# A change to a kernel

A Trainium2 kernel in Tile. Each change is traced through the code before it is run; then its result is given, and at the end why.

## The inputs

From the reference program:

~~~python
kernel_name = 'mk_perceiver_d4_seqx_r4_ac1f24'
~~~

The reference program's inputs, by name, type and shape:

~~~text
x: float32 [16, 64, 256]
ctx_768: float32 [16, 1024, 192]
mask_BxS2_bk0: bool [16, 1024]
L0_xattn_Wq: float32 [256, 256]
L0_xattn_Wk: float32 [256, 192]
L0_xattn_Wv: float32 [256, 192]
L0_xattn_Wo: float32 [256, 256]
L0_attn_ln_w: float32 [256]
L0_attn_ln_b: float32 [256]
L0_attn_in_proj_w: float32 [1288, 256]
L0_attn_conv_w: float32 [768, 4]
L0_attn_conv_b: float32 [768]
L0_attn_dt_bias: float32 [8]
L0_attn_A_log: float32 [8]
L0_attn_D: float32 [8]
L0_attn_norm_w: float32 [512]
L0_attn_out_proj_w: float32 [256, 512]
L0_ffn_gate_w: float32 [8, 256]
L0_ffn_up_w: float32 [8, 256, 256]
L0_ffn_up_b: float32 [8, 256]
L0_ffn_down_w: float32 [8, 256, 256]
L0_ffn_down_b: float32 [8, 256]
L0_ffn_sh_up_w: float32 [256, 256]
L0_ffn_sh_up_b: float32 [256]
L0_ffn_sh_down_w: float32 [256, 256]
L0_ffn_sh_down_b: float32 [256]
L1_xattn_Wq: float32 [256, 512]
L1_xattn_Wk: float32 [192, 512]
L1_xattn_Wv: float32 [192, 512]
L1_xattn_Wo: float32 [512, 256]
L1_xattn_bo: float32 [256]
L1_attn_norm_w: float32 [256]
L1_attn_in_proj_w: float32 [1024, 256]
L1_attn_in_proj_b: float32 [1024]
L1_attn_conv_w: float32 [512, 512, 4]
L1_attn_conv_b: float32 [512]
L1_attn_out_proj_w: float32 [256, 512]
L1_attn_out_proj_b: float32 [256]
L1_attn_A_log: float32 [512, 16]
L1_attn_D_param: float32 [512]
L1_attn_dt: float32 [512]
L1_attn_B_param: float32 [512, 16]
L1_attn_C_param: float32 [512, 16]
L1_ffn_gate_w: float32 [8, 256]
L1_ffn_w1: float32 [8, 256, 1024]
L1_ffn_b1: float32 [8, 1024]
L1_ffn_w2: float32 [8, 1024, 256]
L1_ffn_b2: float32 [8, 256]
L2_xattn_Wq: float32 [256, 512]
L2_xattn_Wk: float32 [192, 512]
L2_xattn_Wv: float32 [192, 512]
L2_xattn_Wo: float32 [512, 256]
L2_xattn_bo: float32 [256]
L2_attn_in_proj_w: float32 [1024, 256]
L2_attn_conv_w: float32 [512, 1, 4]
L2_attn_conv_b: float32 [512]
L2_attn_x_proj_w: float32 [48, 512]
L2_attn_dt_proj_w: float32 [512, 16]
L2_attn_dt_proj_b: float32 [512]
L2_attn_A_log: float32 [512, 16]
L2_attn_D: float32 [512]
L2_attn_norm_w: float32 [512]
L2_attn_out_proj_w: float32 [256, 512]
L2_ffn_gate_w: float32 [8, 256]
L2_ffn_correction_bias: float32 [8]
L2_ffn_Wg: float32 [8, 256, 128]
L2_ffn_Wu: float32 [8, 256, 128]
L2_ffn_Wd: float32 [8, 128, 256]
L2_ffn_Wg_s: float32 [256, 128]
L2_ffn_Wu_s: float32 [256, 128]
L2_ffn_Wd_s: float32 [128, 256]
L3_xattn_ln_x_g: float32 [192]
L3_xattn_ln_x_b: float32 [192]
L3_xattn_ln_l_g: float32 [256]
L3_xattn_ln_l_b: float32 [256]
L3_xattn_qn_g: float32 [64]
L3_xattn_kn_g: float32 [64]
L3_xattn_Wq: float32 [256, 256]
L3_xattn_Wkv: float32 [512, 192]
L3_xattn_Wlkv: float32 [512, 256]
L3_xattn_Wo: float32 [256, 256]
L3_xattn_bo: float32 [256]
L3_attn_Wq: float32 [256, 256]
L3_attn_Wk: float32 [256, 256]
L3_attn_Wv: float32 [256, 256]
L3_attn_Wo: float32 [256, 256]
L3_ffn_wg: float32 [256, 8]
L3_ffn_w1: float32 [8, 256, 1024]
L3_ffn_b1: float32 [8, 1024]
L3_ffn_w2: float32 [8, 1024, 256]
L3_ffn_b2: float32 [8, 256]
~~~

## The kernel

This version passes the check below. Parts that the changes do not touch are left out, as marked.

~~~python
from contextlib import ExitStack
import concourse.bass as bass
import concourse.tile as tile
from concourse import bass_utils, mybir
from concourse._compat import with_exitstack
from concourse.masks import make_identity
F32 = mybir.dt.float32
U8 = mybir.dt.uint8
AF = mybir.ActivationFunctionType
ALU = mybir.AluOpType
AX = mybir.AxisListType
PSUM = bass.MemoryType.PSUM
P = 128
B, TQ, D = 16, 64, 256
N = B * TQ
NT = N // P
S, C = 1024, 192
C1 = C - P
NKC = S // P
class Table:
    def __init__(self, *entries):
        self.at, self.n = {}, 0
# ... lines 23 to 41 left out
def bc(ap, axis, n):
    ap = ap.unsqueeze(axis)
    shape = list(ap.shape)
    shape[axis] = n
    return ap.to_broadcast(shape)
class Queue:
    def __init__(self, then, engine):
        self.then, self.engine = then, engine
# ... lines 50 to 55 left out
class Net:
    def __init__(self, ctx, tc, a):
# ... lines 58 to 61 left out
        self.resid = ctx.enter_context(tc.tile_pool(name="resid", bufs=1))
        self.wpool = ctx.enter_context(tc.tile_pool(name="w", bufs=5))
        self.small = ctx.enter_context(tc.tile_pool(name="small", bufs=2))
# ... lines 65 to 85 left out
        self.rctx = self.resid.tile([P, B, NKC], F32, name="rctx")
# ... lines 87 to 123 left out
    def col(self, name, i=0, n=1, p=P):
        lo, hi = COLS.at[name]
        return self.pcol[:p, lo + i : lo + i + n]
# ... lines 127 to 131 left out
        row = pool.tile([P, D], F32, name="row")
# ... lines 133 to 144 left out
    def in_order(self, ins, engine="pe"):
# ... lines 146 to 154 left out
    def mm(self, out, lhsT, rhs, start=True, stop=True):
        self.in_order(self.nc.tensor.matmul(out, lhsT=lhsT, rhs=rhs, start=start, stop=stop))
    def tr(self, out, in_):
        self.in_order(self.nc.tensor.transpose(out, in_, self.ident))
    def copy(self, i, out, in_):
        if i % 2 == 0:
            self.nc.vector.tensor_copy(out, in_)
        else:
            self.nc.scalar.copy(out, in_)
# ... lines 164 to 169 left out
    def layernorm(self, dst, src, eps=1e-5, twice=None, then=None):
        nc = self.nc
        st = self.small.tile([P, NT, 6], F32, tag="st", name="st")
# ... lines 173 to 218 left out
        st = self.small.tile([P, NKC, 6], F32, tag="st", name="st")
# ... lines 220 to 224 left out
    def xattn_direct(self, L):
        nc, tc, a = self.nc, self.tc, self.a
        dve, act = self.queue("dve", nc.vector), self.queue("act", nc.scalar)
        H = 16
# ... lines 229 to 231 left out
        wo = self.w(a[f"{L}_Wo"].rearrange("(k p) n -> p k n", p=P), [P, 4, D], "wo")
        with ExitStack() as es:
            one = es.enter_context(tc.tile_pool(name=f"{L}one", bufs=1))
            two = es.enter_context(tc.tile_pool(name=f"{L}two", bufs=2))
            thr = es.enter_context(tc.tile_pool(name=f"{L}thr", bufs=2))
            ps_s = es.enter_context(tc.tile_pool(name=f"{L}ps_s", bufs=2, space=PSUM))
            ps_t = es.enter_context(tc.tile_pool(name=f"{L}ps_t", bufs=3, space=PSUM))
            ps_o = es.enter_context(tc.tile_pool(name=f"{L}ps_o", bufs=1, space=PSUM))
            own = one.tile([P, 2], F32, name="own")
# ... lines 241 to 281 left out
            ctxs, kTs, os_ = {}, {}, {}
            both = ps_o.tile([P, 2, 4, TQ], F32, name="o")
            def project(b, piece):
# ... lines 285 to 287 left out
                c0, c1 = ctxs[b]
# ... lines 289 to 302 left out
                else:
                    jh = piece - 2
# ... lines 305 to 309 left out
                    for i in range(2):
                        for n in range(2):
                            rows, jj = slice(n * 64, (n + 1) * 64), 2 * jh + i
# ... lines 313 to 330 left out
            def least(ps):
                nm = self.small.tile([P, 1], F32, tag="nm", name="nm", bufs=4)
                dve.tensor_reduce(nm, ps, AX.X, ALU.max, negate=True)
                return nm
            def exps(ps, nm):
                pr = thr.tile([P, S], F32, tag="pr", name="pr", bufs=4)
# ... lines 337 to 342 left out
            def transposes(dst, pr, jh, copy):
                pt = ps_t.tile([P, 512], F32, tag="t", name="pst")
                for j in range(4):
                    jj = jh * 4 + j
                    self.tr(pt[:, j * P : (j + 1) * P], pr[:, jj * P : (jj + 1) * P])
                copy(dst[:, jh * 4 : jh * 4 + 4, :], pt.rearrange("p (j q) -> p j q", q=P))
            def values(b, c, pT):
                o = both[:, b % 2]
                for j in range(NKC):
                    for h in range(4):
                        self.mm(
                            o[32 * h : 32 * h + 32, c, :],
                            vs[b % 2][:, j, 4 * c + h, :],
                            pT[:, j, h // 2, (h % 2) * TQ : (h % 2 + 1) * TQ],
                            j == 0,
                            j == NKC - 1,
                        )
            def keep(b):
                if b % 2 == 0:
                    os_[b // 2] = two.tile([P, 4, 2, TQ], F32, tag="oT", name="oT")
# ... lines 363 to 380 left out
            prs = [exps(pss[e], least(pss[e])) for e in range(2)]
# ... lines 382 to 386 left out
            for i, (b, c) in enumerate(steps):
# ... lines 388 to 392 left out
                pT = thr.tile([P, NKC, 2, P], F32, tag="pT", name="pT")
# ... lines 394 to 416 left out
                prs, last = nxt, (b, c, pT)
# ... lines 418 to 421 left out
    def xattn_folded(self, L):
        nc, tc, a = self.nc, self.tc, self.a
        dve, act = self.queue("dve", nc.vector), self.queue("act", nc.scalar)
        H, DK = 8, 64
# ... lines 426 to 428 left out
        wo = self.w(a[f"{L}_Wo"].rearrange("(k p) n -> p k n", p=P), [P, 4, D], "wo")
        G, G2 = 4, 2
        T, T2 = G * TQ, G2 * TQ
        with ExitStack() as es:
            one = es.enter_context(tc.tile_pool(name=f"{L}one", bufs=1))
            two = es.enter_context(tc.tile_pool(name=f"{L}two", bufs=2))
            thr = es.enter_context(tc.tile_pool(name=f"{L}thr", bufs=3))
            ps_s = es.enter_context(tc.tile_pool(name=f"{L}ps_s", bufs=5, space=PSUM))
            ps_t = es.enter_context(tc.tile_pool(name=f"{L}ps_t", bufs=1, space=PSUM))
            ps_o = es.enter_context(tc.tile_pool(name=f"{L}ps_o", bufs=1, space=PSUM))
            same = one.tile([P, 32], F32, name="same")
# ... lines 440 to 445 left out
            qws, qTs, ctxs, cxs, pTs, outs, ocs, oTs = ({} for _ in range(8))
# ... lines 447 to 490 left out
            def load(b):
# ... lines 492 to 500 left out
                cxs[b] = two.tile([P, NKC, C], F32, tag="cx", name="cx")
                nc.sync.dma_start(out=cxs[b], in_=a["ctxP"][b])
                pTs[b] = two.tile([P, NKC, 16, 32], F32, tag="pT", name="pT")
            def scores(b, h, between):
                if h == 0:
                    load(b)
                c0, c1 = ctxs[b]
# ... lines 508 to 528 left out
            def least(pss):
                nm = self.small.tile([P, 8], F32, tag="nm", name="nm", bufs=4)
# ... lines 531 to 543 left out
            def exps(pss, m):
                prs = [thr.tile([P, 4, 256], F32, tag="pr", name="pr", bufs=4) for _ in range(2)]
                sm = self.small.tile([P, 8], F32, tag="sm", name="sm", bufs=4)
                for i in range(8):
                    act.activation(
# ... lines 549 to 551 left out
                        bias=m[:, i : i + 1],
# ... lines 553 to 571 left out
            def values(b, js, cols=slice(0, 512)):
                if js[0] == 0 and cols.start == 0:
                    outs[b] = [ps_o.tile([P, 512], F32, tag="o0", name="o0"), None]
                for j in js:
                    pT = pTs[b][:, j].rearrange("p q x -> p (q x)")
                    self.mm(outs[b][0][:, cols], cxs[b][:, j, 0:P], pT[:, cols], j == 0, j == NKC - 1)
            def others(b, cols=slice(0, 512)):
                if cols.start == 0:
                    outs[b][1] = ps_o.tile([P, 512], F32, tag="o1", name="o1")
                for j in range(NKC):
                    rows = slice((j % 2) * 64, (j % 2 + 1) * 64)
                    pT = pTs[b][:, j].rearrange("p q x -> p (q x)")
                    self.mm(outs[b][1][rows, cols], cxs[b][:, j, P:C], pT[:, cols], j < 2, j >= NKC - 2)
            def keep(b):
                if b % G2 == 0:
                    ocs[b // G2] = one.tile([P, 2, H, T2], F32, tag="oc", name="oc")
# ... lines 588 to 590 left out
            def heads(g2):
                oc = ocs[g2]
                oT = oTs[0] = one.tile([P, 4, T2], F32, tag="oT", name="oT")
                ps = ps_t.tile([P, 4, T2], F32, tag="t", name="pso")
                for m in range(4):
                    for i in range(2):
                        for hh in range(2):
                            h = 2 * m + hh
                            self.mm(
                                ps[hh * DK : (hh + 1) * DK, m, :], wv[:, i, h * DK : (h + 1) * DK], oc[:, i, h, :], i == 0, i == 1
                            )
                act.copy(oT, ps)
# ... lines 603 to 623 left out
            for i, (b, h) in enumerate(steps):
                ahead = steps[i + 1] if i + 1 < len(steps) else None
                g, at = (i + 1) // 8, (i + 1) % 8
                prs, sm = now
# ... lines 628 to 679 left out
    def mamba2(self):
        nc, tc, a = self.nc, self.tc, self.a
        dve, act = self.queue("dve", nc.vector), self.queue("act", nc.scalar)
        L = "L0_attn"
        HD, NH, T = 64, 8, TQ
        w_in = a[f"{L}_in_proj_wT"].rearrange("(k p) n -> p k n", p=P)
        wdt = self.w(w_in[:, :, 1280:1288], [P, 2, 8], "wdt")
        wx = self.w(w_in[:, :, 512:1280], [P, 2, 768], "wx")
        wz = self.w(w_in[:, :, 0:512], [P, 2, 512], "wz")
        wo = self.w(a[f"{L}_out_proj_wT"].rearrange("(k p) n -> p k n", p=P), [P, 4, D], "wo")
        halves = [slice(0, 64), slice(64, 128)]
        with ExitStack() as es:
# ... lines 692 to 783 left out
            bias = bc(self.bcast(f"{L}_dt_bias"), 1, NT)
# ... lines 785 to 835 left out
            tile_ps = es.enter_context(tc.tile_pool(name=f"{L}ps", bufs=1, space=PSUM))
# ... lines 837 to 876 left out
            def output(t, yT):
                po = tile_ps.tile([P, 512], F32, tag="o", name="po", bufs=2)
# ... lines 879 to 897 left out
        L = "L1_attn"
# ... lines 899 to 934 left out
    def mamba_conv(self):
        nc, tc, a = self.nc, self.tc, self.a
        dve, act = self.queue("dve", nc.vector), self.queue("act", nc.scalar)
        L = "L1_attn"
        w_in = self.w(a[f"{L}_in_proj_wT"].rearrange("(k p) n -> p k n", p=P), [P, 2, 1024], "w_in")
        wc = [self.w(a[f"{L}_conv_wT"][c * P : (c + 1) * P], [P, 4, 512], f"wc{c}") for c in range(4)]
        wo = self.w(a[f"{L}_out_proj_wT"].rearrange("(k p) n -> p k n", p=P), [P, 4, D], "wo")
# ... lines 942 to 948 left out
            row = one.tile([P, D], F32, name="row")
# ... lines 950 to 1086 left out
    def out_proj(self, oT, wo, pool):
        nc = self.nc
        K = oT.shape[1]
        for t in range(NT):
            ps = pool.tile([P, 512], F32, tag="m", name="po")
            for c in range(K):
                self.mm(ps[:, :D], oT[:, c, t * P : (t + 1) * P], wo[:, c, :], c == 0, c == K - 1)
            nc.vector.tensor_tensor(self.X[:, t, :], self.X[:, t, :], ps[:, :D], ALU.add)
    def mamba1(self):
        nc, tc, a = self.nc, self.tc, self.a
        dve, act = self.queue("dve", nc.vector), self.queue("act", nc.scalar)
        L = "L2_attn"
# ... lines 1099 to 1101 left out
        wx = self.w(a[f"{L}_x_proj_wT"].rearrange("(k p) n -> p k n", p=P), [P, 4, 48], "wx")
        wdt = self.w(a[f"{L}_dt_proj_wT"], [NS, 512], "wdt")
        wo = self.w(a[f"{L}_out_proj_wT"].rearrange("(k p) n -> p k n", p=P), [P, 4, D], "wo")
        with ExitStack() as es:
            one = es.enter_context(tc.tile_pool(name=f"{L}one", bufs=1))
            dram = es.enter_context(tc.tile_pool(name=f"{L}dram", bufs=1, space=bass.MemoryType.DRAM))
            d_C = dram.tile([NS, N], F32, name="d_C")
            u = one.tile([P, 4, N], F32, name="u")
# ... lines 1110 to 1113 left out
            dl2 = one.tile([P, N], F32, name="dl2")
# ... lines 1115 to 1124 left out
            def project(c):
                ps = pss[c] = big.tile([P, N], F32, tag="b", name="psi")
# ... lines 1127 to 1135 left out
            def tap(c):
                accs[c] = two.tile([P, B, TQ], F32, tag="cacc", name="cacc")
                act.mul(accs[c].rearrange("p b t -> p (b t)"), pss[c], self.col(f"{L}_conv_w", 4 * c + 3))
            def taps(c):
                src = pss[c].rearrange("p (b t) -> p b t", t=TQ)
                for k in (2, 1, 0):
                    d = 3 - k
                    dve.scalar_tensor_tensor(
                        accs[c][:, :, d:],
                        src[:, :, : TQ - d],
                        self.col(f"{L}_conv_w", 4 * c + k),
# ... lines 1147 to 1150 left out
            def silu(c):
                act.activation(
                    u[:, c, :], accs[c].rearrange("p b t -> p (b t)"), AF.Silu, bias=self.col(f"{L}_conv_b", c)
# ... lines 1154 to 1159 left out
            xr = pone.tile([48, N], F32, name="xr")
            def low(c):
                for n in range(2):
                    cols = slice(n * 512, (n + 1) * 512)
                    self.mm(px[:48, cols], wx[:, c, :], u[:, c, cols], c == 0, c == 3)
# ... lines 1165 to 1173 left out
            for c in range(4):
                for ins in (
                    nc.gpsimd.tensor_scalar(wo[:, c, :], wo[:, c, :], self.col(f"{L}_norm_w", c), None, ALU.mult),
                    nc.gpsimd.tensor_scalar(dD[:, c, :], self.ident, self.col(f"{L}_D", c), None, ALU.mult),
# ... lines 1178 to 1191 left out
            px = big.tile([P, N], F32, tag="b", name="px")
# ... lines 1193 to 1203 left out
            dls = [xn[:, :N], xn[:, N:], dl2, self.xnT[:, 0, :]]
            es_, ws = (pone.tile([P, 4, N], F32, name=n) for n in ("es", "ws"))
            def step(c):
                ps = pss[c] = big.tile([P, N], F32, tag="b", name="psd")
                for n in range(2):
                    cols = slice(n * 512, (n + 1) * 512)
                    self.mm(ps[:, cols], wdt[:, c * P : (c + 1) * P], xr[:NS, cols])
            def exp(c):
                bias = self.col(f"{L}_dt_proj_b", c)
                act.activation(es_[:, c], pss[c], AF.Abs, bias=bias)
                act.activation(es_[:, c], es_[:, c], AF.Exp, scale=-1.0)
            def rest(c):
                bias = self.col(f"{L}_dt_proj_b", c)
                dve.tensor_scalar(dls[c], pss[c], bias, 0.0, ALU.add, ALU.max)
                dve.tensor_scalar(ws[:, c], es_[:, c], 1.0, None, ALU.add)
                dve.scalar_tensor_tensor(es_[:, c], ws[:, c], 1.0, es_[:, c], ALU.subtract, ALU.subtract)
                dve.tensor_tensor(dls[c], dls[c], es_[:, c], ALU.subtract)
# ... lines 1221 to 1256 left out
            for c in range(4):
                dve.tensor_tensor(dls[c], dls[c], ws[:, c], ALU.add)
                du = two.tile([P, N], F32, tag="du", name="du")
# ... lines 1260 to 1272 left out
            ps_b = es.enter_context(tc.tile_pool(name=f"{L}ps_b", bufs=4, space=PSUM))
            thr = es.enter_context(tc.tile_pool(name=f"{L}thr", bufs=3))
            self.set_order(True)
            dBs, dgs, cbs, hs, rss, sqs = {}, {}, {}, {}, {}, {}
            py = ps_y.tile([P, 4, 512], F32, name="py")
# ... lines 1278 to 1289 left out
            def scan(i, n):
                hf, g, c = units[i]
                ch = slice(c * P, (c + 1) * P)
                pb = ps_b.tile([P, TK], F32, tag="b", name="pb")
                for t in range(4):
                    at = pb[:, t * P : (t + 1) * P]
                    if n == 0:
                        self.tr(at, dBs[hf, g, t][:, ch])
                    else:
                        self.mm(at, duT[:, 4 * hf + t, ch], dgs[hf, g][:, t, :])
# ... lines 1300 to 1305 left out
            def add(i, n):
                hf, g, c = units[i]
                ch = slice(c * P, (c + 1) * P)
                last = g == NG - 1 and n == G - 1
                if g == 0 and n == 0:
                    for t in range(4):
                        tok = slice((4 * hf + t) * P, (4 * hf + t + 1) * P)
                        self.in_order(
                            nc.tensor.matmul(
                                py[:, t, ch],
# ... lines 1316 to 1322 left out
                for t in range(4):
                    self.in_order(
                        nc.tensor.matmul(
                            py[:, t, ch],
# ... lines 1327 to 1334 left out
                if last:
                    y = zs[:, 4 * hf : 4 * hf + 4, ch]
                    dve.tensor_tensor(y, py[:, :, ch], y, ALU.mult)
# ... lines 1338 to 1353 left out
            def output(hf, t):
                tt = 4 * hf + t
                po = ps_b.tile([P, 512], F32, tag="b", name="po")
                for c in range(4):
                    self.mm(po[:, :D], u[:, c, tt * P : (tt + 1) * P], wo[:, c, :], c == 0, c == 3)
                X = self.X[:, tt, :]
                dve.scalar_tensor_tensor(X, po[:, :D], rss[hf][:, t : t + 1], X, ALU.mult, ALU.add)
# ... lines 1361 to 1385 left out
    def rms(self, x, pool, heads, bufs=1):
        nc = self.nc
        sq = pool.tile([P, heads, 64], F32, tag="sq", name="sq", bufs=bufs)
        rn = self.small.tile([P, heads], F32, tag="rn", name="rn")
        p, j, h, _ = x.shape
# ... lines 1391 to 1393 left out
        nc.gpsimd.tensor_tensor(rn, rn, self.mhalf[:, :heads], ALU.pow)
        nc.vector.tensor_tensor(x, x, bc(rn.rearrange("p (j h) -> p j h", j=j), 3, 64), ALU.mult)
    def context_weights(self):
        nc, L = self.nc, "L3_xattn"
        self.x3 = ExitStack()
        own = self.x3.enter_context(self.tc.tile_pool(name=f"{L}ctx", bufs=1))
# ... lines 1400 to 1406 stand in the diff
            pb = pool.tile([P, 512], F32, tag="m", name="pbx")
            for k, n in enumerate((P, C1)):
                bk = own.tile([P, P], F32, name=f"bk{k}")
# ... lines 1410 to 1415 stand in the diff
            for k, n in enumerate((P, C1)):
                self.mm(pm, mean[:n], wx[:n, k, :], k == 0, k == 1)
            for k in range(2):
                nc.vector.tensor_tensor(wx[:, k, :], wx[:, k, :], pm, ALU.subtract)
        return finish
    def xattn3(self):
        nc, tc, a = self.nc, self.tc, self.a
        dve, act = self.queue("dve", nc.vector), self.queue("act", nc.scalar)
        L = "L3_xattn"
        H, KT = 4, NKC + 1
        KEYS = KT * P
        wq = self.w(a[f"{L}_WqT"].rearrange("(k p) n -> p k n", p=P), [P, 2, D], "wq")
        wl = self.w(a[f"{L}_WlkvT"].rearrange("(k p) n -> p k n", p=P), [P, 2, 512], "wl")
        wo = self.w(a[f"{L}_WoT"].rearrange("(k p) n -> p k n", p=P), [P, 2, D], "wo")
        with ExitStack() as es:
            one = es.enter_context(tc.tile_pool(name=f"{L}one", bufs=1))
            two = es.enter_context(tc.tile_pool(name=f"{L}two", bufs=2))
# ... lines 1433 to 1439 stand in the diff
            off = two.tile([B, S], F32, tag="pr", name="off")
            nc.vector.tensor_copy(off, mask8)
            nc.vector.tensor_scalar(off, off, 1.0, -1e30, ALU.subtract, ALU.mult)
            for n in range(2):
# ... lines 1444 to 1447 left out
            pad = one.tile([B // 2, 2, 64], F32, name="pad")
            for i, v in enumerate((0.0, 1e30)):
                nc.gpsimd.memset(pad[:, i, :], v)
            halves = d_off.rearrange("(b two) k -> two b k", two=2)
            for i in range(2):
                for hh in range(2):
                    nc.sync.dma_start(out=halves[i, :, S + hh * 64 : S + hh * 64 + 64], in_=pad[:, (i + hh) % 2, :])
            gain = one.tile([P, 1], F32, name="gain")
            nc.vector.tensor_scalar(
                gain, self.col(f"{L}_qn_g"), self.col(f"{L}_kn_g"), -(64**-0.5), ALU.mult, ALU.mult
            )
            row = one.tile([P, D], F32, name="row")
# ... lines 1460 to 1473 stand in the diff
                return x, n, sq
            def roots(x, n, sq):
                rn = self.small.tile([P, 2 * H], F32, tag="rnk", name="rnk", bufs=6)
                r = rn[:, : n * H]
                dve.tensor_reduce(r, sq[:, : n * H], AX.X, ALU.add)
                nc.gpsimd.tensor_scalar(r, r, 1.0 / 64, 1e-16, ALU.mult, ALU.max)
                nc.gpsimd.tensor_tensor(r, r, self.mhalf[:, : n * H], ALU.pow)
                return x, r.rearrange("p (j h) -> p j h", j=n)
            def scale(x, r):
                dve.tensor_tensor(x, x, bc(r, 3, 64), ALU.mult)
# ... lines 1484 to 1489 stand in the diff
                    nc.sync.dma_start(out=offs[b], in_=d_off[b : b + 1, :].to_broadcast([P, KEYS]))
            def latents(b):
                own = slice(b % 2 * 64, b % 2 * 64 + 64)
                if b % 2 == 0:
                    pl = mid.tile([P, 512], F32, tag="m", name="pkl")
                    for k in range(2):
# ... lines 1496 to 1527 stand in the diff
            def pair(b, k, c):
                return kks[b % 2][:, k, 2 * c : 2 * c + 2, :].rearrange("p h d -> p (h d)")
            def keys_T(b, j, copy):
                if j == 0:
# ... lines 1532 to 1534 left out
                    for n in range(2):
                        turn(pt, 2 * c + n, pair(b, 2 * j + n, c))
                copy(st["kT"][:, :, 2 * j * P : 2 * j * P + 2 * P], pt.rearrange("p (c k) -> p c k", c=2))
            def latents_T(b):
                pt = mid.tile([P, 512], F32, tag="m", name="ptl")
# ... lines 1540 to 1550 stand in the diff
                    for r in range(2):
                        u, rows = (r ^ c) * 64, slice(r * 64, r * 64 + 64)
                        self.mm(pss[c][u : u + 64, : hi - lo], qb[rows, c, b, :], st["kT"][rows, c, lo:hi])
                return pss
            def least(b, pss, lo, hi, prs, nms, c):
                nm = self.small.tile([P, 1], F32, tag="nm3", name="nm3", bufs=12)
                dve.tensor_tensor_reduce(
# ... lines 1558 to 1584 stand in the diff
            rs = one.tile([P, NT], F32, name="rs")
            def norm(g):
                for t in range(4 * g, 4 * g + 4):
                    dve.bn_stats(stats[:, t, :], self.X[:, t, :])
                    dve.bn_aggr(mv[:, t, :], stats[:, t, :])
                ts = slice(4 * g, 4 * g + 4)
                self.rsqrt(rs[:, ts], mv[:, ts, 1], 1.0 + 1e-5, 1e-10, 4)
            def normed(g):
                for t in range(4 * g, 4 * g + 4):
                    dve.tensor_scalar(
                        self.xn[:, t, :], self.X[:, t, :], mv[:, t, 0:1], rs[:, t : t + 1], ALU.subtract, ALU.mult
                    )
            def norm_T(g):
                for c in range(2):
# ... lines 1599 to 1601 left out
                    dve.tensor_scalar(
                        self.xnT[:, c, g * 512 : (g + 1) * 512],
                        ps,
                        self.col(f"{L}_ln_l_g", c),
                        self.col(f"{L}_ln_l_b", c),
# ... lines 1607 to 1609 left out
            def queries(i):
# ... lines 1611 to 1617 left out
                q = two.tile([P, 2, H, 64], F32, tag="q", name="q")
                act.copy(q, ps.rearrange("p (t h d) -> p t h d", t=2, h=H))
# ... lines 1620 to 1653 left out
            keys_T(0, 2, act.copy)
            latents_T(0)
            late = roots(*late)
            scale(*late)
            norm(1)
# ... lines 1659 to 1669 stand in the diff
                keys_T(b, 3, act.copy)
                if more:
                    lat = latents(b + 1)
                    p0 = square(*project(b + 1, 0))
                    lat = square(*lat)
                psl = scores(b, S, KEYS)
                pss = scores(b, 512, S)
                for c in range(2):
                    least(b, psl, S, KEYS, prs, nms, c)
                    least(b, pss, 512, S, prs, nms, c)
# ... lines 1680 to 1685 stand in the diff
                    p1 = project(b + 1, 1)
                dve.reciprocal(sums[:, 1:2], sums[:, 1:2])
                if more:
                    p1 = square(*p1)
                act.mul(prs[1], prs[1], sums[:, 1:2])
# ... lines 1691 to 1699 left out
                    scale(*lat)
                    if b == 0:
                        norm_T(1)
                if 1 <= b <= 3:
                    q = roots(*q)
# ... lines 1705 to 1728 stand in the diff
                    queries_T(b, q[0])
                if b % 2 == 0 and b > 0:
# ... lines 1731 to 1739 stand in the diff
    def attn3(self):
        nc, tc, a = self.nc, self.tc, self.a
        dve, act = self.queue("dve", nc.vector), self.queue("act", nc.scalar)
        L = "L3_attn"
        H, HD = 16, 16
        wqk = self.wpool.tile([P, 2, 2, D], F32, tag="w", name="wqk")
        for i, n in enumerate(("Wq", "Wk")):
            nc.gpsimd.dma_start(out=wqk[:, :, i, :], in_=a[f"{L}_{n}"].rearrange("(k p) n -> p k n", p=P))
        wv = self.w(a[f"{L}_Wv"].rearrange("(k p) n -> p k n", p=P), [P, 2, D], "wv")
        wo = self.w(a[f"{L}_Wo"].rearrange("(k p) n -> p k n", p=P), [P, 2, D], "wo")
        with ExitStack() as es:
# ... lines 1751 to 1754 left out
            own = one.tile([P, 4], F32, name="own")
            nc.gpsimd.memset(own, 0.0)
            for h in range(4):
                nc.gpsimd.memset(own[32 * h : 32 * h + 32, h : h + 1], 1.0 / HD)
            augs, vs = [], []
            for i in range(2):
                aug = one.tile([P, 2 * H, 32], F32, name=f"aug{i}")
                nc.gpsimd.memset(aug, 0.0)
                augs.append(aug)
            for i in range(4):
                v = one.tile([P, H, HD + 1], F32, name=f"v{i}")
                nc.gpsimd.memset(v, 1.0)
                vs.append(v)
            w4 = wqk.rearrange("p k i (h d) -> p (k i h) d", d=HD)
            wm = one.tile([P, 4 * H], F32, name="wm")
            nc.vector.tensor_reduce(wm, w4, AX.X, ALU.add)
            nc.vector.tensor_scalar(wm, wm, 1.0 / HD, None, ALU.mult)
            nc.vector.tensor_tensor(w4, w4, bc(wm, 2, HD), ALU.subtract)
            self.norm_T(mid, "m")
            self.set_order(True)
            st = [{} for _ in range(NT)]
            def project(t):
                tok = slice(t * P, (t + 1) * P)
# ... lines 1778 to 1780 left out
                pv = mid.tile([P, 512], F32, tag="m", name="pv")
                for k in range(2):
                    self.mm(pv[:, :D], self.xnT[:, k, tok], wv[:, k, :], k == 0, k == 1)
                st[t]["p"] = ps, pv
            def keep(t):
                ps, pv = st[t].pop("p")
                ps3 = ps.rearrange("p (h d) -> p h d", d=HD)
                aug = augs[t % 2]
                sq = two.tile([P, 2 * H, HD], F32, tag="sq", name="sq")
                act.activation(sq, ps3, AF.Square, scale=float((HD - 1) ** -0.5))
                act.copy(aug[:, :, :HD], ps3)
                act.copy(vs[t % 4][:, :, :HD], pv[:, :D].rearrange("p (h d) -> p h d", d=HD))
                dve.tensor_reduce(aug[:, :, HD], sq, AX.X, ALU.add)
            def channels(t):
                pts = []
                for i in range(2):
                    pt = mid.tile([P, 4, P], F32, tag="m", name="pt")
                    for c in range(4):
                        h = i * H + 4 * c
                        self.tr(pt[:, c, :], augs[t % 2][:, h : h + 4, :].rearrange("p h d -> p (h d)"))
                    pts.append(pt)
# ... lines 1802 to 1805 left out
            def queries(t):
                qb = st[t]["qb"] = two.tile([P, 4, 2, 4, TQ], F32, tag="qb", name="qb")
                src = st[t].pop("t")[0].rearrange("p c (b q) -> p c b q", q=TQ)
                for h in range(2):
                    act.mul(qb[:, :, :, h, :], src, own[:, h : h + 1])
                for h in range(2, 4):
                    dve.tensor_scalar(qb[:, :, :, h, :], src, own[:, h : h + 1], None, ALU.mult)
            def scores(t):
                qb, ka = st[t].pop("qb"), st[t].pop("ka")
                ps = ps_s.tile([P, 8, 2, TQ], F32, tag="s", name="pss")
                for g in range(8):
                    c, h = divmod(2 * g, 4)
                    for b in range(2):
                        for hh in range(2):
                            r = slice(64 * hh, 64 * hh + 64)
                            self.mm(ps[r, g, b, :], qb[:, c, b, h + hh, :], ka[:, c, b * TQ : (b + 1) * TQ])
                pr = st[t]["pr"] = two.tile([P, 8, 2, TQ], F32, tag="pr", name="pr")
                mx = two.tile([P, 8, 2], F32, tag="mx", name="mx")
                dve.tensor_reduce(mx, ps, AX.X, ALU.max)
                dve.tensor_tensor(pr, ps, bc(mx, 3, TQ), ALU.subtract)
            def exps(t):
                act.activation(st[t]["pr"], st[t]["pr"], AF.Exp)
            def probs_T(t):
                pr = st[t].pop("pr")
                pT = st[t]["pT"] = two.tile([P, 8, 2, TQ], F32, tag="pT", name="pT")
                for i, copy in enumerate((act.copy, dve.tensor_copy)):
                    pt = mid.tile([P, 4, 2, TQ], F32, tag="m", name="ptp")
                    for g in range(4):
                        self.tr(
                            pt[:, g].rearrange("p h q -> p (h q)"), pr[:, 4 * i + g].rearrange("p b k -> p (b k)")
                        )
                    copy(pT[:, 4 * i : 4 * i + 4], pt)
            def values(t):
                pT, v = st[t].pop("pT"), vs[t % 4]
                o = mid.tile([P, 512], F32, tag="m", name="o")
                o3 = o[:, : H * (HD + 1)].rearrange("p (h d) -> p h d", h=H)
                for h in range(H):
                    for b in range(2):
                        r = slice(b * 64, (b + 1) * 64)
                        self.mm(o3[r, h, :], pT[r, h // 2, h % 2, :], v[r, h, :])
                ri = two.tile([P, H], F32, tag="ri", name="ri")
                dve.reciprocal(ri, o3[:, :, HD])
                on = st[t]["on"] = two.tile([P, H, HD], F32, tag="on", name="on")
                dve.tensor_tensor(on, o3[:, :, :HD], bc(ri, 2, HD), ALU.mult)
            def values_T(t):
# ... lines 1851 to 1854 left out
                st[t]["po"] = pt
            def keep_T(t):
                oT = st[t]["oT"] = two.tile([P, 2, P], F32, tag="oT", name="oT")
                dve.tensor_copy(oT, st[t].pop("po")[:, : 2 * P].rearrange("p (c q) -> p c q", c=2))
            def output(t):
                oT = st[t].pop("oT")
                py = mid.tile([P, 512], F32, tag="m", name="py")
                for c in range(2):
                    self.mm(py[:, :D], oT[:, c, :], wo[:, c, :], c == 0, c == 1)
# ... lines 1864 to 1871 left out
            for i in range(NT + 1):
# ... lines 1873 to 1875 left out
                if last:
                    values(i - 1)
# ... lines 1878 to 1890 left out
                if now:
                    probs_T(i)
# ... lines 1893 to 1897 left out
    def gate_logits(self, wg, pool, tag, dst):
        ps = pool.tile([P, 512], F32, tag=tag, name="pgate")
# ... lines 1900 to 1902 left out
        self.nc.vector.tensor_copy(dst, ps[:, : NT * 8].rearrange("p (t e) -> p t e", e=8))
    def softmax8(self, s):
# ... lines 1905 to 1907 left out
        nc.vector.tensor_tensor(s, s, bc(m, 2, 8), ALU.subtract)
# ... lines 1909 to 1918 left out
    def ranks(self, dst, s, n, pool):
# ... lines 1920 to 1922 left out
        other, own = bc(s, 2, n), bc(s, 3, n)
        nc.vector.tensor_tensor(gt, other, own, ALU.is_gt)
        nc.vector.tensor_tensor(eq, other, own, ALU.is_equal)
        nc.vector.tensor_tensor(eq, eq, bc(self.lt8[:, :n, :n], 1, NT), ALU.mult)
        nc.vector.tensor_tensor(gt, gt, eq, ALU.add)
        nc.vector.tensor_reduce(dst, gt, AX.X, ALU.add)
    def add_down_bias(self, comb, i, big, mid, pool, more=None):
        nc = self.nc
        pc = big.tile([P, N], F32, tag="b", name="pc")
        for t in range(NT):
            nc.tensor.transpose(pc[:8, t * P : (t + 1) * P], comb[:, t, :], self.ident)
        cT = pool.tile([9, N], F32, name="combT")
        nc.gpsimd.memset(cT, 1.0)
        nc.vector.tensor_copy(cT[:8], pc[:8, :])
        for t in range(NT):
            tok = slice(t * P, (t + 1) * P)
# ... lines 1939 to 1943 left out
    def experts(self, comb, hidden, act, w_up, w_down, b_up, big, mid, two):
        nc = self.nc
        HC = hidden // P
        for e in range(8):
            wu, wd = w_up(e), w_down(e)
            hT = two.tile([P, HC, N], F32, tag="hT", name="hT")
            for c in range(HC):
                ps = big.tile([P, N], F32, tag="b", name="pu")
# ... lines 1952 to 1960 left out
                nc.scalar.activation(hT[:, c, :], ps, act, bias=self.col(b_up, e * HC + c))
# ... lines 1962 to 1968 left out
    def moe_pools(self, es, L):
        tc = self.tc
        return (
            es.enter_context(tc.tile_pool(name=f"{L}one", bufs=1)),
            es.enter_context(tc.tile_pool(name=f"{L}two", bufs=2)),
            es.enter_context(tc.tile_pool(name=f"{L}big", bufs=2, space=PSUM)),
            es.enter_context(tc.tile_pool(name=f"{L}mid", bufs=4, space=PSUM)),
        )
    def choose(self, wg, d_x, one, mid):
# ... lines 1978 to 1982 left out
        oh, upto, prev, on = (one.tile([P, 8, J], F32, name=n) for n in ("oh", "upto", "prev", "on"))
# ... lines 1984 to 2007 left out
        dve.tensor_tensor(d, pg3, bc(best[:, 0], 2, 8), ALU.subtract)
# ... lines 2009 to 2020 left out
        dve.tensor_tensor(prev, upto, oh, ALU.subtract)
# ... lines 2022 to 2053 left out
        at = one.tile([P, J, NG + 1], F32, name="at")
# ... lines 2055 to 2102 left out
        weight, row, none = (one.tile([P, NG], F32, name=f"row{k}") for k in range(3))
# ... lines 2104 to 2119 left out
    def expert(self, xg, n, wu, wd, bias, act, weight, to, g, d_y, sent, big, mid, two, full=1):
        nc = self.nc
        W, HC = n * P, 8
        pt = mid.tile([P, 2, W], F32, tag="m", name="pxg")
# ... lines 2124 to 2129 left out
        per = N // W
        for c0 in range(0, HC, per):
# ... lines 2132 to 2137 left out
        po = mid.tile([P, 512], F32, tag="m", name="pd")
# ... lines 2139 to 2159 left out
        row = one.tile([P, N], F32, name="numbers")
        self.nc.gpsimd.iota(row, [[1, N]], base=0, channel_multiplier=0, allow_small_or_imprecise_dtypes=True)
# ... lines 2162 to 2166 left out
    def add_sent(self, d_y, sent, last, src, g, row, one, pool, mid):
        nc = self.nc
        sync = mybir.DependencyInfo(mybir.DependencyClass.Sync, mybir.DependencyReason.DATA)
        own = one.tile([P, 1], F32, name="own")
# ... lines 2171 to 2193 left out
        L = "L0_ffn"
# ... lines 2195 to 2237 left out
        L = "L1_ffn"
# ... lines 2239 to 2262 left out
            of = one.tile([P, NG], F32, name="of")
# ... lines 2264 to 2303 left out
        L = "L2_ffn"
        NG, I = 4, P
# ... lines 2306 to 2351 left out
    def ffn3(self):
        nc, a = self.nc, self.a
        L = "L3_ffn"
        CAP = 2 * N // 8
        wg = self.w(a[f"{L}_wg"].rearrange("(k p) n -> p k n", p=P), [P, 2, 8], "wg")
        with ExitStack() as es:
# ... lines 2358 to 2367 left out
            p, oh, pq, _, prod, gate = self.choose(wg, d_x, one, mid)
# ... lines 2369 to 2382 left out
            for e in range(8):
# ... lines 2384 to 2387 left out
                bias = self.col(f"{L}_b1", e * 8, 8)
# ... lines 2389 to 2416 left out
    L = "L0_xattn"
# ... lines 2418 to 2421 left out
    for L in ("L1_xattn", "L2_xattn"):
# ... lines 2423 to 2426 left out
    L = "L0_attn"
    d[f"{L}_in_proj_wT"] = i[f"{L}_in_proj_w"].T
    d[f"{L}_out_proj_wT"] = i[f"{L}_out_proj_w"].T
    L = "L1_attn"
# ... lines 2431 to 2433 left out
    L = "L2_attn"
# ... lines 2435 to 2514 left out
~~~

## The check

Each version is built for the chip and then run in the instruction-level simulator with its race detector on. The run must end, and the outputs must be finite and agree with the reference within bounds. A version can fail by a data race, a semaphore race, a deadlock, NaN or inf, wrong values, a read of memory that it has not written, or a refusal by the build. The simulator fills memory that was never written with NaN and refuses most reads of bytes that still belong to an earlier tile. Tile gives a tile its slot at its first write; tiles of one tag take their slots in the order in which the code first writes them, while other ready work may be reordered; a deadlock over slots is found when the kernel is built. The race detector takes semaphore waits and drains, with what follows from them, as order. Queue order serves between TensorE's matmuls and transposes, except in the row-tile case below; on another engine it does not order a compute instruction's write after an earlier compute instruction's read, whatever the distance. It also counts as data races, when nothing orders them, two engines on one PSUM bank and 32-partition quadrant, reads included; two matmuls from different row tiles of one tiling mode into one bank and quadrant; and two Pool instructions in which different Q7 cores both read or both write the same 16 partitions, the cores being counted from each operand's start partition. A wait on an engine's compute instruction covers its earlier compute instructions. Most reads of SBUF or PSUM bytes last written under another tensor's name are refused, padding included.

## Change 1, to the kernel above

~~~diff
--- before.py
+++ after.py
@@ -1400,7 +1400,8 @@
         wx = own.tile([P, 2, 512], F32, name="wx")
         nc.gpsimd.dma_start(out=wx, in_=self.a[f"{L}_WkvT"].rearrange("(k p) n -> p k n", p=P))
         bx = own.tile([P, 512], F32, name="bx")
-        self.wx, self.bx = wx, bx
+        vb = own.tile([P, 2], F32, name="vb")
+        self.wx, self.bx, self.vb = wx, bx, vb
         mean = own.tile([P, P], F32, name="mean")
         nc.gpsimd.memset(mean, 1.0 / C)
         def finish(pool):
@@ -1410,6 +1411,12 @@
                 nc.vector.tensor_scalar(bk, self.ones, self.col(f"{L}_ln_x_b", k), None, ALU.mult)
                 self.mm(pb, bk[:n], wx[:n, k, :], k == 0, k == 1)
             nc.scalar.copy(bx, pb)
+            pv = pool.tile([P, 512], F32, tag="m", name="pvb")
+            for c in range(2):
+                for k, n in enumerate((P, C1)):
+                    ch = slice(D + c * P, D + (c + 1) * P)
+                    self.mm(pv[:, c : c + 1], wx[:n, k, ch], self.col(f"{L}_ln_x_b", k, p=n), k == 0, k == 1)
+            nc.scalar.copy(vb, pv[:, :2])
             for k in range(2):
                 nc.vector.tensor_scalar(wx[:, k, :], wx[:, k, :], self.col(f"{L}_ln_x_g", k), None, ALU.mult)
             pm = pool.tile([P, 512], F32, tag="m", name="pmx")
@@ -1433,7 +1440,7 @@
             dram = es.enter_context(tc.tile_pool(name=f"{L}dram", bufs=1, space=bass.MemoryType.DRAM))
             mid = es.enter_context(tc.tile_pool(name=f"{L}mid", bufs=7, space=PSUM))
             ps_o = es.enter_context(tc.tile_pool(name=f"{L}ps_o", bufs=1, space=PSUM))
-            wx, bx = self.wx, self.bx
+            wx, bx, vb = self.wx, self.bx, self.vb
             d_off = dram.tile([B, KEYS], F32, name="d_off")
             mask8 = two.tile([B, S], U8, tag="pr", name="mask8")
             nc.scalar.dma_start(out=mask8, in_=a["mask"])
@@ -1460,14 +1467,12 @@
             lo, hi = ROWS.at[f"{L}_bo"]
             nc.scalar.dma_start(out=row, in_=a["prow"][:, lo:hi].to_broadcast([P, D]))
             qb = one.tile([P, 2, B, TQ], F32, name="qb")
-            oT = one.tile([P, 2, N], F32, name="oT")
-            kks, vvs = [], []
+            kks = []
             for i in range(2):
-                for lst, nm in ((kks, "kk"), (vvs, "vv")):
-                    x = one.tile([P, KT, H, 64], F32, name=f"{nm}{i}")
-                    nc.gpsimd.memset(x[64 - 64 * i : 128 - 64 * i, NKC], 0.0)
-                    lst.append(x)
-            ctxs, offs, kvl, st = {}, {}, {}, {}
+                x = one.tile([P, KT, H, 64], F32, name=f"kk{i}")
+                nc.gpsimd.memset(x[64 - 64 * i : 128 - 64 * i, NKC], 0.0)
+                kks.append(x)
+            ctxs, cxs, offs, kvl, vls, pTs, pls, ocs, oTs, st = ({} for _ in range(10))
             def square(x, n):
                 sq = two.tile([P, 2 * H, 64], F32, tag="sq", name="sq")
                 act.activation(sq[:, : n * H].rearrange("p (j h) d -> p j h d", j=n), x, AF.Square)
@@ -1484,6 +1489,9 @@
             def load(b):
                 if b < B:
                     ctxs[b] = self.load_ctxT(two, b)
+            def load_cx(b):
+                cxs[b] = two.tile([P, NKC, C], F32, tag="cx", name="cx")
+                nc.sync.dma_start(out=cxs[b], in_=a["ctxP"][b])
             def load_off(b):
                 if b < B:
                     offs[b] = two.tile([P, KEYS], F32, tag="offb", name="offb")
@@ -1496,32 +1504,30 @@
                         self.mm(pl, self.xnT[:, k, b * TQ : b * TQ + P], wl[:, k, :], k == 0, k == 1)
                     kvl[0] = two.tile([P, 512], F32, tag="kvl", name="kvl")
                     act.copy(kvl[0], pl)
-                for i, dst in enumerate((kks[b % 2], vvs[b % 2])):
-                    nc.gpsimd.tensor_copy(
-                        dst[own, NKC].rearrange("p h d -> p (h d)"), kvl[0][own, i * D : (i + 1) * D]
-                    )
+                    vl = vls[b // 2] = two.tile([P, H, 64], F32, tag="vl", name="vl")
+                    nc.gpsimd.tensor_tensor(vl.rearrange("p h d -> p (h d)"), kvl[0][:, D:], bx[:, D:], ALU.subtract)
+                nc.gpsimd.tensor_copy(kks[b % 2][own, NKC].rearrange("p h d -> p (h d)"), kvl[0][own, :D])
                 return kks[b % 2][:, NKC : NKC + 1], 1
             def project(b, j):
                 c0, c1 = ctxs[b]
-                kk, vv = kks[b % 2], vvs[b % 2]
-                pp = [mid.tile([P, 512], F32, tag="m", name="pkv") for _ in range(2)]
+                kk = kks[b % 2]
+                pp = [mid.tile([P, 512], F32, tag="m", name="pk") for _ in range(2)]
                 for n in range(2):
                     jj = 4 * n + j
-                    self.mm(pp[n], c0[:, jj * P : (jj + 1) * P], wx[:, 0, :], True, False)
+                    self.mm(pp[n][:, :D], c0[:, jj * P : (jj + 1) * P], wx[:, 0, :D], True, False)
                 for n in range(2):
                     r = slice(n * 64, (n + 1) * 64)
-                    self.mm(pp[n], c1[r, j * P : (j + 1) * P], wx[r, 1, :], False, True)
+                    self.mm(pp[n][:, :D], c1[r, j * P : (j + 1) * P], wx[r, 1, :D], False, True)
                 for n in range(2):
-                    for i, dst in enumerate((kk, vv)):
-                        jj = 4 * n + j
-                        dve.scalar_tensor_tensor(
-                            dst[:, 2 * j + n].rearrange("p h d -> p (h d)"),
-                            pp[n][:, i * D : (i + 1) * D],
-                            self.rctx[:, b, jj : jj + 1],
-                            bx[:, i * D : (i + 1) * D],
-                            ALU.mult,
-                            ALU.add,
-                        )
+                    jj = 4 * n + j
+                    dve.scalar_tensor_tensor(
+                        kk[:, 2 * j + n].rearrange("p h d -> p (h d)"),
+                        pp[n][:, :D],
+                        self.rctx[:, b, jj : jj + 1],
+                        bx[:, :D],
+                        ALU.mult,
+                        ALU.add,
+                    )
                 return kk[:, 2 * j : 2 * j + 2], 2
             def turn(pt, at, x):
                 self.tr(pt[:, at * P : (at + 1) * P], x)
@@ -1540,11 +1546,12 @@
                 for c in range(2):
                     turn(pt, c, pair(b, NKC, c))
                 act.copy(st["kT"][:, :, S:], pt[:, : 2 * P].rearrange("p (c k) -> p c k", c=2))
-            def last_T(prs):
+            def last_T(b, prs):
+                pls[b] = two.tile([P, 2, P], F32, tag="pl", name="pl", bufs=3)
                 pt = mid.tile([P, 512], F32, tag="m", name="pto")
                 for c in range(2):
                     turn(pt, c, prs[c][:, S:])
-                act.copy(st["pT"][:, :, NKC, :], pt[:, : 2 * P].rearrange("p (c q) -> p c q", c=2))
+                act.copy(pls[b], pt[:, : 2 * P].rearrange("p (c q) -> p c q", c=2))
             def scores(b, lo, hi):
                 pss = [mid.tile([P, 512], F32, tag="m", name="pss") for _ in range(2)]
                 for c in range(2):
@@ -1558,27 +1565,67 @@
                     prs[c][:, lo:hi], pss[c][:, : hi - lo], offs[b][:, lo:hi], 1.0, nms[c], ALU.add, ALU.min, nm
                 )
                 nms[c] = nm
-            def probs_T(c, pr):
+            def probs_T(b, c, pr):
+                if c == 0:
+                    pTs[b] = two.tile([P, NKC, 2, P], F32, tag="pT", name="pT")
+                r = self.rctx[:, b, :].rearrange("p (n j) -> p j n", n=2)
                 for jh in range(2):
                     pt = mid.tile([P, 512], F32, tag="m", name="ptp")
                     for j in range(4):
                         turn(pt, j, pr[:, (4 * jh + j) * P : (4 * jh + j + 1) * P])
-                    act.copy(st["pT"][:, c, 4 * jh : 4 * jh + 4, :], pt.rearrange("p (j q) -> p j q", q=P))
-            def values(b, c):
-                for j in range(KT):
-                    for h in range(2):
-                        u = (h ^ c) * TQ
-                        self.mm(
-                            st["po"][h * 64 : (h + 1) * 64, c * TQ : (c + 1) * TQ],
-                            vvs[b % 2][:, j, 2 * c + h, :],
-                            st["pT"][:, c, j, u : u + TQ],
-                            j == 0,
-                            j == KT - 1,
-                        )
+                    dve.tensor_tensor(
+                        pTs[b][:, 4 * jh : 4 * jh + 4, c, :].rearrange("p (j n) q -> p j n q", n=2),
+                        pt.rearrange("p (j n q) -> p j n q", j=2, n=2),
+                        bc(r[:, 2 * jh : 2 * jh + 2], 3, P),
+                        ALU.mult,
+                    )
+            def tile_of(b, k):
+                return cxs[b][:, 4 * (k % 2) + k // 2], pTs[b][:, k].rearrange("p c q -> p (c q)")
+            def values(b):
+                st["o"] = ps_o.tile([P, 2, 2 * P], F32, tag="o", name="o")
+                for k in range(NKC):
+                    cx, pT = tile_of(b, k)
+                    self.mm(st["o"][:, 0, :], cx[:, :P], pT, k == 0, False)
+            def others(b):
+                for k in range(NKC):
+                    cx, pT = tile_of(b, k)
+                    self.mm(st["o"][k % 2 * 64 : k % 2 * 64 + 64, 1, :], cx[:, P:], pT, False, k >= NKC - 2)
+                if b % 2 == 0:
+                    ocs[0] = one.tile([P, 2, 2 * H // 2, 2, TQ], F32, tag="oc", name="oc")
+                act.copy(ocs[0][:, :, :, b % 2, :], st["o"].rearrange("p i (h q) -> p i h q", q=TQ))
+            def heads(m):
+                po = mid.tile([P, 512], F32, tag="m", name="poh")
+                po = po[:, : 2 * P].rearrange("p (c q) -> p c q", c=2)
+                for c in range(2):
+                    for i in range(2):
+                        for hh in range(2):
+                            h = 2 * c + hh
+                            self.mm(
+                                po[hh * 64 : hh * 64 + 64, c, :],
+                                wx[:, i, D + h * 64 : D + (h + 1) * 64],
+                                ocs[0][:, i, 2 * c + (hh ^ c)].rearrange("p b q -> p (b q)"),
+                                c == 0 and i == 0,
+                                False,
+                            )
+                for c in range(2):
+                    for bb in range(2):
+                        own = slice(bb * 64, bb * 64 + 64)
+                        for hh in range(2):
+                            u = (hh ^ c) * TQ
+                            self.mm(
+                                po[hh * 64 : hh * 64 + 64, c, bb * TQ : (bb + 1) * TQ],
+                                vls[m][own, 2 * c + hh, :],
+                                pls[2 * m + bb][own, c, u : u + TQ],
+                                False,
+                                True,
+                            )
+                oT = oTs[m] = two.tile([P, 2, P], F32, tag="oT", name="oT")
+                for c in range(2):
+                    act.activation(oT[:, c], po[:, c], AF.Identity, bias=vb[:, c : c + 1])
             def output(t):
                 ps = mid.tile([P, 512], F32, tag="m", name="po")
                 for c in range(2):
-                    self.mm(ps[:, :D], oT[:, c, t * P : (t + 1) * P], wo[:, c, :], c == 0, c == 1)
+                    self.mm(ps[:, :D], oTs[t][:, c, :], wo[:, c, :], c == 0, c == 1)
                 dve.tensor_tensor(self.X[:, t, :], self.X[:, t, :], ps[:, :D], ALU.add)
             stats = one.tile([P, NT, 6], F32, name="stats")
             mv = one.tile([P, NT, 2], F32, name="mv")
@@ -1659,11 +1706,11 @@
             for b in range(B):
                 more = b + 1 < B
                 load(b + 2)
+                load_cx(b)
                 load_off(b + 1)
                 prs = [two.tile([P, KEYS], F32, tag="pr", name="pr") for _ in range(2)]
                 nms = [3e38, 3e38]
                 sums = self.small.tile([P, 2], F32, tag="sums", name="sums")
-                st["po"] = ps_o.tile([P, 2 * TQ], F32, tag="o", name="po")
                 pss = scores(b, 0, 512)
                 for c in range(2):
                     least(b, pss, 0, 512, prs, nms, c)
@@ -1680,6 +1727,8 @@
                     act.activation(prs[c], prs[c], AF.Exp, bias=nms[c], scale=-1.0, accum_out=sums[:, c : c + 1])
                 if more:
                     p0, lat = roots(*p0), roots(*lat)
+                if b > 0:
+                    values(b - 1)
                 dve.reciprocal(sums[:, 0:1], sums[:, 0:1])
                 act.mul(prs[0], prs[0], sums[:, 0:1])
                 if more:
@@ -1705,24 +1754,25 @@
                 if more:
                     p2 = roots(*p2)
                     late = project(b + 1, 3)
-                st["pT"] = one.tile([P, 2, KT, P], F32, tag="pT", name="pT")
-                probs_T(0, prs[0])
+                if b > 0:
+                    others(b - 1)
+                probs_T(b, 0, prs[0])
                 if more:
                     keys_T(b + 1, 0, act.copy)
-                last_T(prs)
+                last_T(b, prs)
                 if more:
                     late = square(*late)
-                probs_T(1, prs[1])
+                probs_T(b, 1, prs[1])
                 if more:
                     scale(*p1)
                     late = roots(*late)
                     scale(*p2)
                     latents_T(b + 1)
                     keys_T(b + 1, 1, act.copy)
+                if b % 2 == 0 and b > 0:
+                    heads(b // 2 - 1)
                 if 1 <= b <= 3:
                     scale(*q)
-                values(b, 0)
-                values(b, 1)
                 if more:
                     keys_T(b + 1, 2, act.copy)
                 if 1 <= b <= 3:
@@ -1731,9 +1781,11 @@
                     output(b // 2 - 1)
                 if more:
                     scale(*late)
-                act.copy(oT[:, :, b * TQ : (b + 1) * TQ], st["po"].rearrange("p (c q) -> p c q", c=2))
                 if 1 <= b <= NT:
                     nc.gpsimd.tensor_tensor(self.X[:, b - 1, :], self.X[:, b - 1, :], row, ALU.add)
+            values(B - 1)
+            others(B - 1)
+            heads(NT - 1)
             output(NT - 1)
             self.set_order(False)
         self.x3.close()
~~~

### Trace

1. The hunks in order.
- 1400: new SBUF tile `vb` [P, 2].
- 1410: PSUM tile `pv` (tag "m"), four one-column matmuls, `nc.scalar.copy(vb, pv[:, :2])`.
- 1433: `vb` fetched.
- 1460: `oT` [P, 2, N] and `vvs` removed, `kks` kept with its memsets.
- 1484: `load_cx`, tag "cx" [P, 8, 192], 2 slots.
- 1496: `vl` (tag "vl") written by GpSimd; `project` keeps the key columns `[:D]` only.
- 1540: `last_T` writes `pls[b]` (tag "pl", 3 slots).
- 1558: `probs_T` writes `pTs[b]` on VectorE; new `values`, `others`, `heads`; PSUM tile `o` [P, 2, 256]; `oc` (1 slot), `oT` (2 slots).
- 1659 to 1731: `st["po"]` removed; calls of `load_cx(b)`, `values(b - 1)`, `others(b - 1)`, `heads(b // 2 - 1)`, and a tail after the loop.

2. `pv` and `vb`. The order is (c, k) = (0,0) start, (0,1), (1,0) start, (1,1). Column 0 is finished before column 1's start clears the bank's bits, and that start leaves data alone. The k=1 matmul reads `wx[:64, 1]` against 64 bias rows. It reads from partition 0, as the k=1 matmul of `pb` does, so there is only one row tile of its mode. It reads `wx` before the gain is multiplied in, as `pb` does, so `vb` is the value half of `bx` in column form. This closes.

3. `project`. `pp[0]` and `pp[1]` are separate live tiles, so row tiles 0..63 and 64..127 write different banks. Narrowing to `[:, :D]` keeps start on the first matmul over all 128 partitions. Slot 2j+n of `kk` holds context tile 4n+j. `tile_of` gives k=0→0, k=1→4, k=3→5, k=7→7, which matches. In `probs_T`, `r[p, j, n]` is `rctx[b, 4n+j]`, and for jh=1 slots 4..7 take j=2,3, which also matches. The VectorE multiply has one PSUM input, which is legal.

4. Slots.
- "cx": `cxs[b]` is last read by `others(b)` in trip b+1. `cxs[b+2]` is loaded at the top of trip b+2, after that read.
- "pT": `pTs[b]` is written after `others(b-1)`, and the slot it reuses was freed in trip b-1.
- "vl": `vls[m]` is written in trip 2m-1 and read by `heads(m)` in trip 2m+2. `vls[m+2]` arrives in trip 2m+3, so two slots suffice.
- "pl": `heads(m)` in trip 2m+2 follows `last_T(2m+2)`, so 2m, 2m+1 and 2m+2 are live, which is three slots.
- "oc": filled in trips 2m+1 and 2m+2 before `heads(m)`; the next is first written in trip 2m+3.
- "o": evacuated by `act.copy` in `others(b-1)` before `values(b)` one trip later.
No slot cycle forms. The SBUF changes roughly cancel: `vvs` (18 KiB), the old `oT` (8 KiB) and the old `pT` (9 KiB) leave, and `cx` (12), `pT` (16), `oc` (4), `pl` (3), `vl` (2) and `oT` (2) arrive. The total cannot be formed from the printed lines. PSUM stays at 7 + 1 banks.

5. `values` and `others` in one bank. `o` is 2048 bytes, one bank. `values` at k=0 starts over all four quadrants, clearing the whole bank's bits and setting columns 0..255. `others` has start False throughout. At k=0 it meets clear bits in columns 256..511 of partitions 0..63 and overwrites; k=1 does the same on 64..127; k=2..7 add. The Trainium skill, "PSUM — Partial Sum Buffer", names this idiom: start only on the first matmul in the bank and quadrant, with disjoint columns. Both halves contract over all 128 rows, so these are column tiles, not row tiles. Every byte of `o` is written before the copy. The `values` group never gets stop=True; the same page reports no effect of that flag on hardware, and whether the builder demands it is not printed.

6. First loop of `heads`. At c=0, i=0, hh=0 starts on partitions 0..63 and hh=1 on 64..127, which are different quadrants. At c=1, i=0 finds columns 128..255 clear and overwrites. All these matmuls contract over 128 rows. For i=1, `wx[:, 1]` must hold the last 64 channels in both partition halves, and `project` already reads `wx[r, 1, :]` for both. The packing of `WkvT` is left out. The head index `2c + (hh ^ c)` agrees with `u = (r ^ c) * 64` in `scores`. The values are consistent: subtracting `bx[:, D:]` from `vl` and adding `vb` once relies on the probabilities summing to 1.

7. Second loop of `heads`. Does it place two row tiles in one bank and quadrant? The operands are `vls[m][own, 2 * c + hh, :]` and `pls[2 * m + bb][own, c, u : u + TQ]` with `own = slice(bb * 64, bb * 64 + 64)`. Each is a 64-row, 64-column matmul, so all eight share one tiling mode. For c=0:
- bb=0, hh=0: rows 0..63, output partitions 0..63, columns 0..63.
- bb=0, hh=1: rows 0..63, output partitions 64..127, columns 0..63.
- bb=1, hh=0: rows 64..127, output partitions 0..63, columns 64..127.
- bb=1, hh=1: rows 64..127, output partitions 64..127, columns 64..127.
All write `po`, one [P, 512] tile and so one bank. The first and third come from row tiles 0 and 64 and both write quadrants 0 and 1. The PSUM page says different row tiles cannot access one bank at once and that software must synchronise them; disjoint columns do not help.

8. Does anything order them? The matmul between them has the same mode and is no wait or drain. The third may wait for the ScalarE copy into `pls[2m+1]`, but that copy precedes `heads` and says nothing of the first matmul's completion. Queue order does not serve across row tiles. The body of `in_order` is left out. The printed passing code avoids this pairing: `scores` sends row tile r to partitions `(r ^ c) * 64` of `pss[c]`, `project` uses one bank per row tile, and `values` in `attn3` writes partitions `r` from rows `r`. The old `values` of this layer contracted over all 128 rows. No printed line makes the third matmul wait on the first, so the pair is unordered.

9. Remaining places. `load_ctxT` and the prologue call of `latents(0)` are left out; `output(b // 2 - 1)` follows `heads` in the same trip. `vl` reads SBUF tiles only, which is legal on GpSimd, and `kvl[0]` is fully written by `act.copy`. The removed `vv` memsets and the old `oT` copy leave no reader behind.

10. Weighing. The missing stop flag of step 5 and the SBUF total of step 4 rest on unseen behaviour. The row-tile conflict of steps 7 and 8 follows from printed lines and recurs in every call of `heads`, first in `heads(0)` in trip b=2. The forecast is a data race on the PSUM bank of `po`.

Verdict before the run: it fails with a data race (chance of passing: 17 in 100).

### Result

The version failed with a data race.

~~~text
PsumBankConflict: PSUM bank conflict (core 0): PE WRITE(poh_23078) and the earlier PE WRITE(poh_23078) both use PSUM bank 6, partitions 0-31, and nothing orders them: the earlier instruction is PE instruction #12959 and engine PE is only synchronized with PE instructions through #12944. PSUM collision: two Tensor Engine matmuls from different row tiles (stationary operands at SBUF partitions 0 and 64, tiling mode 64x64) write the same PSUM bank quadrant (partitions 0-63 and 0-63) without ordering. The PE array runs different row tiles of one tiling mode concurrently; on trn2 this is NRT error 1004 (PSUM_COLLISION) at 4 or more fp32 columns per matmul and silently wrong sums at 1-2 columns.
Prior Instruction I-23087 :  PE Matmult out=[dt.float32@poh_23078_set:[[512, 64], [1, 64]]] in=[dt.float32@pl_22621_set:[[256, 64], [1, 64]], dt.float32@vl_22400_set:[[256, 64], [1, 64]]] start_tensor_calc=False stop_tensor_calc=True tile_size=(64, 64) tile_position=(0, 0) 
Current Instruction I-23089 :  PE Matmult out=[dt.float32@poh_23078_set+64:[[512, 64], [1, 64]]] in=[dt.float32@pl_22832_set+16384:[[256, 64], [1, 64]], dt.float32@vl_22400_set+16384:[[256, 64], [1, 64]]] start_tensor_calc=False stop_tensor_calc=True tile_size=(64, 64) tile_position=(64, 0) 
~~~

## Trying a fix

Steps 7 and 8 found this: #12959 in `heads`, on partitions 64..127, writes the `po` bank beside I-23087's write from partitions 0..63, both 64x64. A repair must give all eight latent matmuls one row tile; contracting over 128 rows does, with no extra bank.

~~~diff
--- before.py
+++ after.py
@@ -1610,11 +1610,10 @@
                 for c in range(2):
                     for bb in range(2):
-                        own = slice(bb * 64, bb * 64 + 64)
                         for hh in range(2):
                             u = (hh ^ c) * TQ
                             self.mm(
                                 po[hh * 64 : hh * 64 + 64, c, bb * TQ : (bb + 1) * TQ],
-                                vls[m][own, 2 * c + hh, :],
-                                pls[2 * m + bb][own, c, u : u + TQ],
+                                vls[m][:, 2 * c + hh, :],
+                                pls[2 * m + bb][:, c, u : u + TQ],
                                 False,
                                 True,
~~~

All matmuls of `heads` now contract over 128 rows, so only column tiles remain. The added rows belong to the other batch of the pair. `pad` gives those keys 1e30, so `exp` makes their probabilities exactly 0, and `vl` is finite and fully written. Slots and banks stay as they were. The main risks are a later fault that the race hid, or wrong values from the left-out packing of `WkvT`; both look smaller than the cure. Chance of passing: 83 in 100.

The patched version stopped with an error in the simulator.

~~~text
RuntimeError: I-23089: start=False matmul into poh_23078 outside an open accumulation group in that PSUM bank (none started, already stopped, or the data belongs to another group): missing start=True?
~~~

### A second try, on top of the first

The first fault is gone: no bank conflict is reported, and a refusal that it hid now shows. I-23087 is the latent matmul c=0, bb=0, hh=0 of `heads`; I-23089 is c=0, bb=1, hh=0, on the same output partitions 0..63. The start on that half is given once, at `c == 0 and i == 0`, so the whole of `po` there is one accumulation group. The second loop passes stop True on every matmul, so I-23087 closes the group and I-23089 adds to a closed one. I-23088 wrote the other half, whose group was still open. A repair can leave each half's group open until its last matmul, which is c=1, bb=1. A new start would clear the bits of the sums already there. In `others`, each half already stops only at its last k.

~~~diff
--- before.py
+++ after.py
@@ -1617,5 +1617,5 @@
                                 pls[2 * m + bb][:, c, u : u + TQ],
                                 False,
-                                True,
+                                c == 1 and bb == 1,
                             )
                 oT = oTs[m] = two.tile([P, 2, P], F32, tag="oT", name="oT")
~~~

Each half of `po` now has one start and one stop, the stop on its last matmul for hh=0 and hh=1, and everything between finds an open group. The other columns never carry a stop of their own, but `o` is read in that state in `others(0)` before this point without complaint. What remains open is the comparison of values, which rests on the left-out packing of `WkvT` and on bounds not shown. No slot or bank changes. Chance of passing: 86 in 100.

The patched version passed the check.

The run confirms both patches together in the simulator; it was not run on a chip. Reading all 128 rows cures the race. The first try errs in "#12959 in `heads`, on partitions 64..127": that number belongs to the earlier write, from row tile 0. Its "must give all eight latent matmuls one row tile" is too strong: separate banks would also separate them. No other printed place needs mending.

## Why change 1 failed

The rule comes from the Trainium skill, "PSUM — Partial Sum Buffer": matmuls from different row tiles of one tiling mode may not write one bank and quadrant unsynchronised. Before the change, in the full-row reads of `values`, `memset` had zeroed the other batch's rows of `vvs`, and `pad` already drove the probabilities of those keys to zero. After the patch the rows of `vls` are not zero, so the zeros in `pls` alone keep the other batch out.

The second refusal has its own rule, taken from its message: here, in `heads`, a matmul with start False needs an open group in its bank. On a chip the race would do harm: that page reports error 1004 from 4 fp32 columns upward, and these matmuls write 64. The same page reports no effect of the stop flag there, so the second try only meets the simulator's check on groups; the first try is what cures the race.

The trace in hindsight. Steps 7 and 8 decided it, and both hold. Step 8 rested partly on the left-out body of `in_order`; the first message settles that it adds no wait here. Step 6 rested on the unprinted packing of `WkvT`; the patched version's values agree with the reference, which bears it out. Step 10's trip b=2 is likely, but the message does not name it.

The trace weighed the missing stop on `values` but not the stop True on all matmuls of the second loop of `heads`, which the run after the first try refused. The two doubts of step 10, that missing stop and the SBUF total (35 KiB out, 39 KiB in), did not fail the check: the patched version keeps both unchanged.

To carry over. When a change slices matmul operands to fewer than 128 rows, list the row tile and the output bank and quadrant of each matmul. Two row tiles of one tiling mode need different banks, different quadrants or something that orders them, such as a wait; disjoint columns do not separate them. For the simulator's check on groups, where several matmuls share one start, give none before the last of them on the same output partitions a stop.
